# A change to a kernel

A Trainium2 kernel in Tile for eight cores. Each change is traced through the code before it is run; then its result is given, and at the end why.

## The inputs

From the reference program:

~~~python
kernel_name = 'mk_seq_postln_d1_jaxref_r4_a90ee1'
~~~

The reference program's inputs, by name, type and shape, before any split over the cores:

~~~text
L0_attn_x: bfloat16 [1, 4096, 512]
L0_attn_Wq: bfloat16 [2048, 512]
L0_attn_Wk: bfloat16 [512, 512]
L0_attn_Wv: bfloat16 [512, 512]
L0_attn_Wo: bfloat16 [512, 2048]
L0_ffn_SU_ug: bfloat16 [512]
L0_ffn_SU_dp: bfloat16 [2048]
L0_ffn_Wscale_ug: bfloat16 [4096]
L0_ffn_Wscale_dp: bfloat16 [512]
L0_ffn_W_up: bfloat16 [2048, 512]
L0_ffn_W_gate: bfloat16 [2048, 512]
L0_ffn_W_down: bfloat16 [512, 2048]
~~~

## The kernel

This version passes the check below.

~~~python
import numpy as np
import ml_dtypes
import concourse.bass as bass
import concourse.tile as tile
from concourse import mybir
BF = mybir.dt.bfloat16
F32 = mybir.dt.float32
ALU = mybir.AluOpType
ACT = mybir.ActivationFunctionType
ALL = ("core_a", "core_b", "hbm")
GROUP = [list(range(8))]
def input_shard_spec():
    return {
        "L0_attn_x": (None, ALL, None),
        "L0_attn_Wq": (ALL, None),
        "L0_attn_Wo": (None, ALL),
        "L0_ffn_Wscale_dp": (ALL,),
        "L0_ffn_W_up": (ALL, None),
        "L0_ffn_W_gate": (ALL, None),
        "L0_ffn_W_down": (ALL, None),
    }
def _hadamard(n):
    h = np.array([[1.0]])
    while h.shape[0] < n:
        h = np.block([[h, h], [h, -h]])
    return h
def _tables():
    bf = ml_dtypes.bfloat16
    ident = np.eye(128)
    h128 = _hadamard(128)
    t4 = np.kron(np.eye(32), _hadamard(4))
    t16 = np.kron(np.eye(8), _hadamard(16))
    kk = np.arange(128)
    mask = np.tile((kk[:, None] <= kk[None, :]).astype(np.float64), (1, 4))
    consts = np.concatenate([ident, h128, t4, t16, mask], axis=1).astype(bf)
    inv = 1.0 / 10000.0 ** (np.arange(0, 128, 2, dtype=np.float32) / 128)
    ang = np.arange(4096, dtype=np.float32)[:, None] * inv.astype(np.float32)
    cos = np.concatenate([np.cos(ang), np.cos(ang)], 1).T
    sin = np.concatenate([-np.sin(ang), np.sin(ang)], 1).T
    rope = np.stack([cos, sin], 1).reshape(128, 2, 8, 512).transpose(2, 0, 1, 3)
    rope = np.ascontiguousarray(rope).astype(bf)
    pre = np.zeros((8, 128, 7, 128))
    for r in range(8):
        for s in range(r):
            pre[r, :, s, :] = np.eye(128)
    return consts, rope, pre.astype(bf)
def kernel(tc, ins, outs):
    nc = tc.nc
    out = outs[0]
    consts_np, rope_np, pre_np = _tables()
    d_const = nc.inline_tensor(consts_np, "k_consts")
    d_rope = nc.inline_tensor(rope_np, "k_rope")
    d_pre = nc.inline_tensor(pre_np, "k_pre")
    pid = nc.sync.partition_id()
    x = ins["L0_attn_x"]
    EPS = 1e-6
    LN_EPS = 1e-5
    PE = mybir.EngineType.PE
    def after(inst, *deps, sync=True):
        cls = mybir.DependencyClass.Sync if sync else mybir.DependencyClass.NoSync
        for d in deps:
            tc.add_manual_dep(
                inst.ins, d.ins.name, mybir.DependencyInfo(cls, mybir.DependencyReason.DATA), reason="order"
            )
    from contextlib import ExitStack
    with ExitStack() as st:
        P = st.enter_context(tc.sbuf_pool(name="per", bufs=1))
        W2 = st.enter_context(tc.sbuf_pool(name="tmp", bufs=2))
        A3 = st.enter_context(tc.sbuf_pool(name="att", bufs=3))
        PS = st.enter_context(tc.psum_pool(name="ps", bufs=4))
        PS2 = st.enter_context(tc.psum_pool(name="ps2", bufs=2))
        def ptile(shape, dt, name):
            return P.tile(shape, dt, name=name)
        ident_t = ptile([128, 128], BF, "ident")
        consts = ptile([128, 896], BF, "consts")
        rope = ptile([128, 2, 512], BF, "rope")
        preI = ptile([128, 7, 128], BF, "preI")
        x_nat = ptile([128, 4, 512], BF, "x_nat")
        xT = ptile([128, 4, 512], BF, "xT")
        kfT = ptile([128, 4, 512], BF, "kfT")
        va = ptile([128, 4, 4, 130], BF, "va")
        Sj = ptile([128, 4, 4, 130], BF, "Sj")
        s_tot = ptile([128, 520], BF, "s_tot")
        kf = ptile([128, 4, 4, 128], BF, "kf")
        x1 = kf[:].rearrange("p a b c -> p a (b c)")
        x1T = xT
        neghalf = ptile([128, 1], F32, "neghalf")
        WQ = ptile([128, 8, 1024], BF, "WQ")
        WO = ptile([128, 8, 1024], BF, "WO")
        WUG = ptile([128, 8, 2048], BF, "WUG")
        WD = ptile([128, 8, 1024], BF, "WD")
        S_all = ptile([128, 8, 520], BF, "S_all")
        kvw = ptile([128, 16, 512], BF, "kvw")
        Yv = [WQ[:, :, 0:512], WQ[:, :, 512:1024], kvw[:, 0:8, :], kvw[:, 8:16, :]]
        nat52 = ptile([64, 128], BF, "nat52")
        fsc = ptile([128, 52], F32, "fsc")
        fcg = ptile([128, 16], F32, "fcg")
        fcu = ptile([128, 16], F32, "fcu")
        fsu = ptile([128, 4], F32, "fsu")
        q_cm = ExitStack()
        N = q_cm.enter_context(tc.sbuf_pool(name="nat", bufs=1))
        QT = q_cm.enter_context(tc.sbuf_pool(name="qtmp", bufs=4))
        wk_nat, wv_nat, wkT, wvT = (kvw[:, 4 * i : 4 * i + 4, :] for i in range(4))
        wq_nat = N.tile([128, 2, 512], BF, name="wq_nat")
        shq = N.tile([128, 1024], BF, name="shq")
        wo_nat = N.tile([128, 4, 256], BF, name="wo_nat")
        wu_nat = N.tile([128, 8, 128], BF, name="wu_nat")
        wg_nat = N.tile([128, 8, 128], BF, name="wg_nat")
        wd_nat = wq_nat[:].rearrange("p a (b c) -> p (a b) c", b=4)
        sho = shq
        shug = N.tile([128, 2048], BF, name="shug")
        shd = wo_nat[:].rearrange("p a b -> p (a b)")
        v_wd = N.tile([128, 64], BF, name="v_wd")
        cc = st.enter_context(
            tc.collective(
                replica_groups=GROUP,
                shared_outs=[t[:] for t in (WQ, WO, WUG, WD, S_all, kvw)],
                sems=9,
            )
        )
        sems = list(cc.sems)
        def gather(dst, src, sem, dep=()):
            inc = cc.remote_dma_broadcast_einops(dst, src, remote_sem=sem, repeat="R p f -> S p R f")
            for d in dep:
                after(cc.last_trigger, d)
            cc.wait_inc(sem, inc, acquire=[dst])
            return cc.last_trigger
        wsc = ins["L0_ffn_Wscale_ug"]
        def bcast(ap, n):
            return ap.rearrange("(o n) -> o n", o=1).broadcast_to([128, n])
        def flat_p(ap):
            return ap.rearrange("(c p) -> c p", p=128)
        nc.sync.dma_start(out=ident_t[:], in_=d_const[:, 0:128])
        nc.scalar.dma_start(out=wq_nat[:], in_=ins["L0_attn_Wq"].rearrange("(j p) f -> p j f", p=128))
        nc.sync.dma_start(out=x_nat[:], in_=x[0].rearrange("(j p) f -> p j f", p=128))
        nc.scalar.dma_start(out=wk_nat, in_=ins["L0_attn_Wk"].rearrange("(j p) f -> p j f", p=128))
        nc.sync.dma_start(out=rope[:], in_=d_rope[bass.ds(pid, 1)].rearrange("o p t f -> (o p) t f"))
        def load_wv():
            return nc.sync.dma_start(out=wv_nat, in_=ins["L0_attn_Wv"].rearrange("(j p) f -> p j f", p=128))
        def load_fold(t, n):
            flat = ins[n].rearrange("a (c p) -> (a c) p", p=128)
            nc.sync.dma_start(out=t, in_=flat.rearrange("(g q) p -> q g p", q=128))
        def load_late(i):
            if i == 0:
                nc.sync.dma_start(out=wo_nat[:], in_=ins["L0_attn_Wo"].rearrange("(j p) f -> p j f", p=128))
            elif i == 1:
                nc.sync.dma_start(out=consts[:], in_=d_const[:, 128:1024])
                nc.sync.dma_start(out=nat52[0:32, :], in_=flat_p(wsc[:]))
                nc.sync.dma_start(out=nat52[32:48, :], in_=flat_p(ins["L0_ffn_SU_dp"][:]))
                nc.sync.dma_start(out=nat52[48:52, :], in_=flat_p(ins["L0_ffn_SU_ug"][:]))
            elif i == 2:
                nc.sync.dma_start(out=preI[:], in_=d_pre[bass.ds(pid, 1)].rearrange("o p s e -> (o p) s e"))
                nc.sync.dma_start(out=v_wd[:], in_=bcast(ins["L0_ffn_Wscale_dp"][:], 64))
            elif i == 3:
                load_fold(wu_nat[:], "L0_ffn_W_up")
            elif i == 4:
                load_fold(wg_nat[:], "L0_ffn_W_gate")
            elif i == 5:
                load_fold(wd_nat, "L0_ffn_W_down")
        ident = ident_t[:]
        h128 = consts[:, 0:128]
        t4 = consts[:, 128:256]
        t16 = consts[:, 256:384]
        mask = consts[:, 384:896]
        cos = rope[:, 0, :]
        sin = rope[:, 1, :]
        nc.gpsimd.memset(va[:, :, :, 128:130], 1.0)
        nc.gpsimd.memset(neghalf[:], -0.5)
        def mm():
            return PS.tile([128, 512], F32, name="mm")
        def transpose_to(dst, blocks, eng):
            pt = PS.tile([128, 1024], BF, name="mm")
            for i, b in enumerate(blocks):
                nc.tensor.transpose(pt[:, i * 128 : (i + 1) * 128], b, ident)
            src = pt[:, : 128 * len(blocks)]
            return nc.vector.tensor_copy(dst, src) if eng == "v" else nc.scalar.copy(dst, src)
        st.enter_context(tc.manual_schedule(engines={PE, mybir.EngineType.SP}))
        for half in range(2):
            transpose_to(
                shq[:].rearrange("p (k r) -> p k r", k=4)[:, 2 * half : 2 * half + 2, :],
                [wq_nat[:, j, k * 128 : (k + 1) * 128] for k in (2 * half, 2 * half + 1) for j in range(2)],
                "sv"[half],
            )
        wq_sent = gather(WQ[:], shq[:], sems[0])
        def to_t(src, dst):
            r = []
            for half in range(2):
                ks = (2 * half, 2 * half + 1)
                r.append(
                    transpose_to(
                        dst[:, 2 * half : 2 * half + 2, :],
                        [src[:, j, k * 128 : (k + 1) * 128] for k in ks for j in range(4)],
                        "sv"[half],
                    )
                )
            return r
        to_t(x_nat, xT)
        after(load_wv(), wq_sent)
        to_t(wk_nat, wkT)
        late_i = [0]
        def feature_map(raw, dst, pool_cos):
            t1 = QT.tile([128, 2, 512], BF, name="t1")
            rot = QT.tile([128, 2, 512], BF, name="rot")
            cb = cos.unsqueeze(1).broadcast_to([128, 2, 512])
            sb = sin.unsqueeze(1).broadcast_to([128, 2, 512])
            nc.sync.dma_start(out=rot[0:64], in_=raw[64:128])
            swap = nc.sync.dma_start(out=rot[64:128], in_=raw[0:64])
            load_late(late_i[0])
            late_i[0] += 1
            (nc.gpsimd if pool_cos else nc.vector).tensor_tensor(t1[:], raw[:], cb, ALU.mult)
            nc.vector.tensor_tensor(rot[:], rot[:], sb, ALU.mult)
            nc.vector.tensor_tensor(t1[:], t1[:], rot[:], ALU.add)
            nc.scalar.activation(rot[:], t1[:], ACT.Exp)
            nc.gpsimd.tensor_scalar(raw[:], t1[:], 1.0, 1.0, ALU.mult, ALU.add)
            nc.vector.tensor_scalar(rot[:], rot[:], 1.0, None, ALU.min)
            nc.vector.tensor_tensor(dst, rot[:], raw[:], ALU.max)
            return swap
        for g in range(2):
            raw = QT.tile([128, 2, 512], BF, name="raw")
            for i in range(2):
                kv = 2 * g + i
                ps = mm()
                for k in range(4):
                    nc.tensor.matmul(
                        ps[:], wkT[:, k, kv * 128 : (kv + 1) * 128], xT[:, k, :], start=(k == 0), stop=(k == 3)
                    )
                nc.scalar.copy(raw[:, i, :], ps[:])
            feature_map(raw, kfT[:, 2 * g : 2 * g + 2, :], g == 1)
        def q_group(g, dst):
            raw = QT.tile([128, 2, 512], BF, name="raw")
            for i in range(2):
                h = 2 * g + i
                ps = mm()
                wq = WQ[:, h // 2, :].rearrange("p (k r) -> p k r", k=4)
                for k in range(4):
                    nc.tensor.matmul(
                        ps[:],
                        wq[:, k, (h % 2) * 128 : (h % 2 + 1) * 128],
                        xT[:, k, :],
                        start=(k == 0),
                        stop=(k == 3),
                    )
                nc.scalar.copy(raw[:, i, :], ps[:])
            return feature_map(raw, dst, g % 2 == 0 and g < 6)
        qf = ptile([128, 16, 512], BF, "qf")
        def qg(g):
            return q_group(g, qf[:, 2 * g : 2 * g + 2, :])
        def fold_a(w_nat, tm, half):
            p1 = mm()
            for g in range(4):
                nc.tensor.matmul(p1[:, g * 128 : (g + 1) * 128], w_nat[:, half * 4 + g, :], tm, start=True, stop=True)
            m = W2.tile([128, 512], BF, name="foldm")
            nc.scalar.copy(m[:], p1[:])
            return m
        def fold_b(m, evac, half):
            p2 = mm()
            nc.tensor.matmul(p2[:], h128, m[:], start=True, stop=True)
            evac(half, p2)
        def evac_ug(which):
            def f(half, p2):
                o = shug[:].rearrange("p (w c r) -> p w c r", w=2, c=4)[:, which, :, half * 128 : (half + 1) * 128]
                nc.scalar.copy(o, p2[:].rearrange("p (r c) -> p c r", c=4))
            return f
        def evac_d(half, p2):
            o = shd.rearrange("p (c o) -> p c o", c=16)[:, :, half * 32 : (half + 1) * 32]
            s = v_wd[:, half * 32 : (half + 1) * 32].unsqueeze(1).broadcast_to([128, 16, 32])
            nc.vector.tensor_tensor(o, p2[:].rearrange("p (o c) -> p c o", c=16), s, ALU.mult)
        folds = [(wu_nat, t4, evac_ug(0), h) for h in range(2)]
        folds += [(wg_nat, t4, evac_ug(1), h) for h in range(2)]
        folds += [(wd_nat, t16, evac_d, h) for h in range(2)]
        prev = []
        def fold(n):
            for _ in range(n):
                cur = None
                if folds:
                    w, tm, ev, h = folds.pop(0)
                    cur = (fold_a(w, tm, h), ev, h)
                if prev:
                    fold_b(*prev.pop())
                if cur is not None:
                    prev.append(cur)
        def transp_kf(jj):
            transpose_to(
                kf[:, 2 * jj : 2 * jj + 2, :, :].rearrange("p a b c -> p (a b c)"),
                [kfT[:, kv, j * 128 : (j + 1) * 128] for j in (2 * jj, 2 * jj + 1) for kv in range(4)],
                "sv"[jj],
            )
        stp = PS2.tile([128, 2, 512], F32, name="num")
        def local_state(j):
            for kv in range(4):
                nc.tensor.matmul(
                    stp[:, kv // 2, (kv % 2) * 256 : (kv % 2) * 256 + 130],
                    kf[:, j, kv, :],
                    va[:, j, kv, :],
                    start=(j == 0 and kv % 2 == 0),
                    stop=True,
                    skip_group_check=True,
                )
            sv = stp[:].rearrange("p b (t w) -> p (b t) w", w=256)[:, :, 0:130]
            if j < 3:
                nc.scalar.copy(Sj[:, j + 1], sv)
            else:
                nc.vector.tensor_copy(s_tot[:].rearrange("p (a b) -> p a b", a=4), sv)
        def v_proj():
            to_t(wv_nat, wvT)
            for j in range(4):
                ps = mm()
                for k in range(4):
                    nc.tensor.matmul(ps[:], xT[:, k, j * 128 : (j + 1) * 128], wvT[:, k, :], start=(k == 0), stop=(k == 3))
                nc.scalar.copy(va[:, j, :, 0:128], ps[:].rearrange("p (a b) -> p a b", a=4))
        qg(0)
        qg(1)
        v_proj()
        transpose_to(
            sho[:].rearrange("p (c o) -> p c o", c=2),
            [wo_nat[:, j, c * 128 : (c + 1) * 128] for c in range(2) for j in range(4)],
            "s",
        )
        qg(2)
        transp_kf(0)
        transp_kf(1)
        local_state(0)
        local_state(1)
        sw = qg(3)
        local_state(2)
        local_state(3)
        gather(S_all[:], s_tot[:], sems[1])
        wo_inc = 0
        def send_wo(i, dep):
            q = slice(i * 256, (i + 1) * 256)
            inc = cc.remote_dma_broadcast_einops(
                WO[:, :, q], sho[:, q], remote_sem=sems[2], repeat="R p f -> S p R f"
            )
            after(cc.last_trigger, dep)
            return inc
        wo_inc += send_wo(0, sw)
        pt = PS.tile([128, 1024], BF, name="mm")
        nc.tensor.transpose(pt[:, 0:52], nat52[0:52, :], ident[0:52, 0:52])
        nc.vector.tensor_copy(fsc[:], pt[:, 0:52])
        nc.gpsimd.tensor_scalar(fcg[:], fsc[:, 16:32], 0.5, 1.0, ALU.mult, ALU.mult)
        nc.gpsimd.tensor_tensor(fcu[:], fsc[:, 0:16], fsc[:, 16:32], ALU.mult)
        nc.gpsimd.tensor_tensor(fcu[:], fcu[:], fsc[:, 32:48], ALU.mult)
        nc.gpsimd.tensor_scalar(fcu[:], fcu[:], float(0.5 / np.sqrt(2048.0)), 1.0, ALU.mult, ALU.mult)
        nc.gpsimd.tensor_scalar(fsu[:], fsc[:, 48:52], float(1.0 / np.sqrt(512.0)), 1.0, ALU.mult, ALU.mult)
        wo_inc += send_wo(1, qg(4))
        wo_inc += send_wo(2, qg(5))
        sw = qg(6)
        pp = PS2.tile([128, 2, 512], F32, name="num")
        for b in range(2):
            for r in range(7):
                nc.tensor.matmul(
                    pp[:, b, 0:260], preI[:, r, :], S_all[:, r, b * 260 : (b + 1) * 260], start=(r == 0), stop=(r == 6)
                )
        ppv = pp[:, :, 0:260]
        sv = [Sj[:, j].rearrange("p (b a) w -> p b (a w)", b=2) for j in range(4)]
        nc.scalar.copy(sv[0], ppv)
        for j in range(1, 4):
            nc.vector.tensor_tensor(sv[j], ppv, sv[j], ALU.add)
        q_last = qg(7)
        wo_inc += send_wo(3, q_last)
        cc.wait_inc(sems[2], wo_inc, acquire=[WO[:]])
        def layernorm(ps, res, dst):
            s = W2.tile([128, 512], F32, name="ln_s")
            nc.vector.tensor_tensor(s[:], ps[:], res, ALU.add)
            bs = W2.tile([128, 6], F32, name="ln_bs")
            nc.vector.bn_stats(bs[:], s[:])
            mv = W2.tile([128, 2], F32, name="ln_mv")
            nc.vector.bn_aggr(mv[:], bs[:])
            rs = W2.tile([128, 1], F32, name="ln_rs")
            nc.vector.tensor_scalar(rs[:], mv[:, 1:2], LN_EPS, None, ALU.add)
            rs2 = W2.tile([128, 1], F32, name="ln_rs2")
            nc.gpsimd.tensor_tensor(rs2[:], rs[:], neghalf[:], ALU.pow)
            nc.vector.tensor_scalar(dst, s[:], mv[:, 0:1], rs2[:], ALU.subtract, ALU.mult)
        st_sc, st_num, st_nT, st_po = {}, {}, {}, {}
        def tsl(j):
            return slice(j * 128, (j + 1) * 128)
        def step_s(u):
            j, kv = divmod(u, 4)
            ps = mm()
            nc.tensor.matmul(ps[:], kfT[:, kv, tsl(j)], qf[:, 4 * kv : 4 * kv + 4, tsl(j)], start=True, stop=True)
            sc = A3.tile([128, 4, 128], BF, name="sc")
            nc.vector.tensor_tensor(sc[:].rearrange("p a b -> p (a b)"), ps[:], mask, ALU.mult)
            st_sc[u] = sc
        def step_n(u):
            j, kv = divmod(u, 4)
            sc = st_sc.pop(u)
            num = PS2.tile([128, 2, 512], F32, name="num")
            for i in range(4):
                o = num[:, i // 2, (i % 2) * 256 : (i % 2) * 256 + 129]
                nc.tensor.matmul(
                    o, qf[:, 4 * kv + i, tsl(j)], Sj[:, j, kv, 0:129], start=True, stop=False, skip_group_check=True
                )
                nc.tensor.matmul(o, sc[:, i, :], va[:, j, kv, 0:129], start=False, stop=True, skip_group_check=True)
            nv = num[:].rearrange("p b (t w) -> p (b t) w", w=256)
            rd = A3.tile([128, 4, 1], F32, name="rd")
            nc.vector.tensor_scalar(rd[:], nv[:, :, 128:129], EPS, None, ALU.add)
            rd2 = A3.tile([128, 4, 1], F32, name="rd2")
            nc.vector.reciprocal(rd2[:], rd[:])
            nm = A3.tile([128, 4, 128], BF, name="nm")
            if kv % 2:
                nc.vector.tensor_tensor(nm[:], nv[:, :, 0:128], rd2[:].broadcast_to([128, 4, 128]), ALU.mult)
            else:
                for i in range(4):
                    nc.scalar.activation(nm[:, i, :], nv[:, i, 0:128], ACT.Copy, scale=rd2[:, i, :])
            st_num[u] = nm
        def step_t(u):
            nm = st_num.pop(u)
            nT = A3.tile([128, 4, 128], BF, name="nT")
            transpose_to(nT[:].rearrange("p a b -> p (a b)"), [nm[:, i, :] for i in range(4)], "s")
            st_nT[u] = nT
        def step_w(u):
            j, kv = divmod(u, 4)
            nT = st_nT.pop(u)
            if kv == 0:
                st_po[j] = mm()
            po = st_po[j]
            for i in range(4):
                h = 4 * kv + i
                nc.tensor.matmul(
                    po[:],
                    nT[:, i, :],
                    WO[:, h // 2, (h % 2) * 512 : (h % 2 + 1) * 512],
                    start=(h == 0),
                    stop=(h == 15),
                )
            if kv == 3:
                layernorm(po, x_nat[:, j, :], x1[:, j, :])
        def step_x(j):
            pt = PS.tile([128, 8, 128], BF, name="mm")
            for k in range(4):
                nc.tensor.transpose(pt[:, k, 0:128], x1[:, j, k * 128 : (k + 1) * 128], ident)
            nc.vector.tensor_tensor(
                x1T[:, :, tsl(j)], pt[:, 0:4, :], fsu[:].unsqueeze(2).broadcast_to([128, 4, 128]), ALU.mult
            )
        for u in range(16 + 3):
            if u < 16:
                step_s(u)
            if 0 <= u - 1 < 16:
                step_n(u - 1)
            if 0 <= u - 2 < 16:
                step_t(u - 2)
            if 0 <= u - 3 < 16:
                step_w(u - 3)
            if 1 <= u <= 7:
                fold(1)
                if u == 5:
                    gather(WUG[:], shug[:], sems[3], dep=[q_last])
                elif u == 7:
                    gather(WD[:], shd, sems[4])
            if u >= 8 and (u - 8) % 4 == 0:
                step_x((u - 8) // 4)
        q_cm.close()
        F2 = st.enter_context(tc.sbuf_pool(name="ffn2", bufs=2, reuse_waits="tile"))
        hT = qf
        def gate_up(half, R):
            hs = slice(half * 256, (half + 1) * 256)
            wr = WUG[:, R, :].rearrange("p (w c r) -> p w c r", w=2, c=4)
            if R % 2:
                gu = [mm()[:].rearrange("p (b t) -> p b t", b=2) for _ in range(2)]
            else:
                gp = PS2.tile([128, 2, 2, 256], F32, name="num")
                gu = [gp[:, 0], gp[:, 1]]
            for which in (1, 0):
                for b in range(2):
                    for k in range(4):
                        nc.tensor.matmul(
                            gu[1 - which][:, b, :],
                            wr[:, which, k, b * 128 : (b + 1) * 128],
                            x1T[:, k, hs],
                            start=(k == 0),
                            stop=(k == 3),
                            skip_group_check=True,
                        )
            th = F2.tile([128, 2, 256], F32, name="th")
            for b in range(2):
                nc.scalar.activation(
                    th[:, b, :], gu[0][:, b, :], ACT.Tanh, scale=fcg[:, 2 * R + b : 2 * R + b + 1]
                )
            sg = F2.tile([128, 2, 256], BF, name="sg")
            nc.vector.scalar_tensor_tensor(sg[:], th[:], 1.0, gu[0], ALU.add, ALU.mult)
            for b in range(2):
                nc.vector.scalar_tensor_tensor(
                    hT[:, 2 * R + b, hs],
                    gu[1][:, b, :],
                    fcu[:, 2 * R + b : 2 * R + b + 1],
                    sg[:, b, :],
                    ALU.mult,
                    ALU.mult,
                )
        def down(j):
            pd = mm()
            for c in range(16):
                nc.tensor.matmul(
                    pd[:], hT[:, c, tsl(j)], WD[:, :, c * 64 : (c + 1) * 64], start=(c == 0), stop=(c == 15)
                )
            y = F2.tile([128, 512], BF, name="y")
            layernorm(pd, x1[:, j, :], y[:])
            inc = cc.remote_dma_broadcast_einops(Yv[j], y[:], remote_sem=sems[5 + j], repeat="R p f -> S p R f")
            cc.wait_inc(sems[5 + j], inc, acquire=[Yv[j]])
            ov = out[0].rearrange("(r j p) f -> j r p f", r=8, j=4)[j]
            nc.sync.dma_start(out=ov.rearrange("r p f -> p r f"), in_=Yv[j])
        for R in range(8):
            gate_up(0, R)
            if R == 1:
                step_x(3)
        gate_up(1, 0)
        gate_up(1, 1)
        down(0)
        down(1)
        for R in range(2, 8):
            gate_up(1, R)
        down(2)
        down(3)
~~~

## The check

Each version is built for the chip and then run in the instruction-level simulator with its race detector on. The run must end, and the outputs must be finite and agree with the reference within bounds. A version can fail by a data race, a semaphore race, a deadlock, NaN or inf, wrong values, a read of memory that it has not written, or a refusal by the build. The simulator fills memory that was never written with NaN and refuses most reads of bytes that still belong to an earlier tile. Tile gives a tile its slot at its first write; tiles of one tag take their slots in the order in which the code first writes them, while other ready work may be reordered; a deadlock over slots is found when the kernel is built. The race detector takes semaphore waits and drains, with what follows from them, as order. Queue order serves between TensorE's matmuls and transposes, except in the row-tile case below; on another engine it does not order a compute instruction's write after an earlier compute instruction's read, whatever the distance. It also counts as data races, when nothing orders them, two engines on one PSUM bank and 32-partition quadrant, reads included; two matmuls from different row tiles of one tiling mode into one bank and quadrant; and two Pool instructions in which different Q7 cores both read or both write the same 16 partitions, the cores being counted from each operand's start partition. A wait on an engine's compute instruction covers its earlier compute instructions. Most reads of SBUF or PSUM bytes last written under another tensor's name are refused, padding included.

## Change 1, to the kernel above

~~~diff
--- before.py
+++ after.py
@@ -55,7 +55,8 @@
     x = ins["L0_attn_x"]
     EPS = 1e-6
     LN_EPS = 1e-5
-    PE = mybir.EngineType.PE
+    ET = mybir.EngineType
+    ALL_ENG = {ET.PE, ET.SP, ET.Activation, ET.DVE, ET.Pool}
     def after(inst, *deps, sync=True):
         cls = mybir.DependencyClass.Sync if sync else mybir.DependencyClass.NoSync
         for d in deps:
@@ -97,7 +98,7 @@
         fcg = ptile([128, 16], F32, "fcg")
         fcu = ptile([128, 16], F32, "fcu")
         fsu = ptile([128, 4], F32, "fsu")
-        q_cm = ExitStack()
+        q_cm = st.enter_context(ExitStack())
         N = q_cm.enter_context(tc.sbuf_pool(name="nat", bufs=1))
         QT = q_cm.enter_context(tc.sbuf_pool(name="qtmp", bufs=4))
         wk_nat, wv_nat, wkT, wvT = (kvw[:, 4 * i : 4 * i + 4, :] for i in range(4))
@@ -174,7 +175,7 @@
                 nc.tensor.transpose(pt[:, i * 128 : (i + 1) * 128], b, ident)
             src = pt[:, : 128 * len(blocks)]
             return nc.vector.tensor_copy(dst, src) if eng == "v" else nc.scalar.copy(dst, src)
-        st.enter_context(tc.manual_schedule(engines={PE, mybir.EngineType.SP}))
+        st.enter_context(tc.manual_schedule(engines=ALL_ENG))
         for half in range(2):
             transpose_to(
                 shq[:].rearrange("p (k r) -> p k r", k=4)[:, 2 * half : 2 * half + 2, :],
@@ -197,54 +198,45 @@
         to_t(x_nat, xT)
         after(load_wv(), wq_sent)
         to_t(wk_nat, wkT)
+        qf = ptile([128, 16, 512], BF, "qf")
+        cb = cos.unsqueeze(1).broadcast_to([128, 2, 512])
+        sb = sin.unsqueeze(1).broadcast_to([128, 2, 512])
         late_i = [0]
-        def feature_map(raw, dst, pool_cos):
+        feat = []
+        def stage_a(hook=None):
+            g = len(feat)
+            raw = QT.tile([128, 2, 512], BF, name="raw")
+            for i in range(2):
+                ps = mm()
+                for k in range(4):
+                    if g < 2:
+                        w = wkT[:, k, (2 * g + i) * 128 : (2 * g + i + 1) * 128]
+                    else:
+                        w = WQ[:, g - 2, :].rearrange("p (k r) -> p k r", k=4)[:, k, i * 128 : (i + 1) * 128]
+                    nc.tensor.matmul(ps[:], w, xT[:, k, :], start=(k == 0), stop=(k == 3))
+                nc.scalar.copy(raw[:, i, :], ps[:])
+                if hook is not None:
+                    hook(i)
             t1 = QT.tile([128, 2, 512], BF, name="t1")
             rot = QT.tile([128, 2, 512], BF, name="rot")
-            cb = cos.unsqueeze(1).broadcast_to([128, 2, 512])
-            sb = sin.unsqueeze(1).broadcast_to([128, 2, 512])
             nc.sync.dma_start(out=rot[0:64], in_=raw[64:128])
             swap = nc.sync.dma_start(out=rot[64:128], in_=raw[0:64])
             load_late(late_i[0])
             late_i[0] += 1
-            (nc.gpsimd if pool_cos else nc.vector).tensor_tensor(t1[:], raw[:], cb, ALU.mult)
+            (nc.gpsimd if g in (1, 2, 4, 6) else nc.vector).tensor_tensor(t1[:], raw[:], cb, ALU.mult)
+            feat.append((raw, t1, rot))
+            return swap
+        def stage_b(g):
+            raw, t1, rot = feat[g]
             nc.vector.tensor_tensor(rot[:], rot[:], sb, ALU.mult)
             nc.vector.tensor_tensor(t1[:], t1[:], rot[:], ALU.add)
             nc.scalar.activation(rot[:], t1[:], ACT.Exp)
             nc.gpsimd.tensor_scalar(raw[:], t1[:], 1.0, 1.0, ALU.mult, ALU.add)
+        def stage_c(g):
+            raw, t1, rot = feat[g]
+            dst = kfT[:, 2 * g : 2 * g + 2, :] if g < 2 else qf[:, 2 * g - 4 : 2 * g - 2, :]
             nc.vector.tensor_scalar(rot[:], rot[:], 1.0, None, ALU.min)
             nc.vector.tensor_tensor(dst, rot[:], raw[:], ALU.max)
-            return swap
-        for g in range(2):
-            raw = QT.tile([128, 2, 512], BF, name="raw")
-            for i in range(2):
-                kv = 2 * g + i
-                ps = mm()
-                for k in range(4):
-                    nc.tensor.matmul(
-                        ps[:], wkT[:, k, kv * 128 : (kv + 1) * 128], xT[:, k, :], start=(k == 0), stop=(k == 3)
-                    )
-                nc.scalar.copy(raw[:, i, :], ps[:])
-            feature_map(raw, kfT[:, 2 * g : 2 * g + 2, :], g == 1)
-        def q_group(g, dst):
-            raw = QT.tile([128, 2, 512], BF, name="raw")
-            for i in range(2):
-                h = 2 * g + i
-                ps = mm()
-                wq = WQ[:, h // 2, :].rearrange("p (k r) -> p k r", k=4)
-                for k in range(4):
-                    nc.tensor.matmul(
-                        ps[:],
-                        wq[:, k, (h % 2) * 128 : (h % 2 + 1) * 128],
-                        xT[:, k, :],
-                        start=(k == 0),
-                        stop=(k == 3),
-                    )
-                nc.scalar.copy(raw[:, i, :], ps[:])
-            return feature_map(raw, dst, g % 2 == 0 and g < 6)
-        qf = ptile([128, 16, 512], BF, "qf")
-        def qg(g):
-            return q_group(g, qf[:, 2 * g : 2 * g + 2, :])
         def fold_a(w_nat, tm, half):
             p1 = mm()
             for g in range(4):
@@ -308,32 +300,38 @@
                 for k in range(4):
                     nc.tensor.matmul(ps[:], xT[:, k, j * 128 : (j + 1) * 128], wvT[:, k, :], start=(k == 0), stop=(k == 3))
                 nc.scalar.copy(va[:, j, :, 0:128], ps[:].rearrange("p (a b) -> p a b", a=4))
-        qg(0)
-        qg(1)
+        wo_inc = [0]
+        def send_wo(i):
+            q = slice(i * 256, (i + 1) * 256)
+            wo_inc[0] += cc.remote_dma_broadcast_einops(
+                WO[:, :, q], sho[:, q], remote_sem=sems[2], repeat="R p f -> S p R f"
+            )
+        stage_a()
+        stage_a()
+        stage_b(0)
+        stage_a()
+        stage_b(1)
+        stage_c(0)
         v_proj()
+        stage_b(2)
+        stage_c(1)
+        stage_a()
+        transp_kf(0)
+        transp_kf(1)
+        stage_b(3)
+        stage_c(2)
+        stage_a(hook=lambda i: local_state(i))
         transpose_to(
             sho[:].rearrange("p (c o) -> p c o", c=2),
             [wo_nat[:, j, c * 128 : (c + 1) * 128] for c in range(2) for j in range(4)],
             "s",
         )
-        qg(2)
-        transp_kf(0)
-        transp_kf(1)
-        local_state(0)
-        local_state(1)
-        sw = qg(3)
-        local_state(2)
-        local_state(3)
+        stage_b(4)
+        stage_c(3)
+        stage_a(hook=lambda i: local_state(2 + i))
         gather(S_all[:], s_tot[:], sems[1])
-        wo_inc = 0
-        def send_wo(i, dep):
-            q = slice(i * 256, (i + 1) * 256)
-            inc = cc.remote_dma_broadcast_einops(
-                WO[:, :, q], sho[:, q], remote_sem=sems[2], repeat="R p f -> S p R f"
-            )
-            after(cc.last_trigger, dep)
-            return inc
-        wo_inc += send_wo(0, sw)
+        stage_b(5)
+        stage_c(4)
         pt = PS.tile([128, 1024], BF, name="mm")
         nc.tensor.transpose(pt[:, 0:52], nat52[0:52, :], ident[0:52, 0:52])
         nc.vector.tensor_copy(fsc[:], pt[:, 0:52])
@@ -342,9 +340,15 @@
         nc.gpsimd.tensor_tensor(fcu[:], fcu[:], fsc[:, 32:48], ALU.mult)
         nc.gpsimd.tensor_scalar(fcu[:], fcu[:], float(0.5 / np.sqrt(2048.0)), 1.0, ALU.mult, ALU.mult)
         nc.gpsimd.tensor_scalar(fsu[:], fsc[:, 48:52], float(1.0 / np.sqrt(512.0)), 1.0, ALU.mult, ALU.mult)
-        wo_inc += send_wo(1, qg(4))
-        wo_inc += send_wo(2, qg(5))
-        sw = qg(6)
+        stage_a()
+        stage_b(6)
+        stage_c(5)
+        send_wo(0)
+        stage_a()
+        stage_b(7)
+        stage_c(6)
+        send_wo(1)
+        stage_a()
         pp = PS2.tile([128, 2, 512], F32, name="num")
         for b in range(2):
             for r in range(7):
@@ -353,12 +357,14 @@
                 )
         ppv = pp[:, :, 0:260]
         sv = [Sj[:, j].rearrange("p (b a) w -> p b (a w)", b=2) for j in range(4)]
+        stage_b(8)
+        stage_c(7)
+        send_wo(2)
+        q_last = stage_a()
         nc.scalar.copy(sv[0], ppv)
+        stage_c(8)
         for j in range(1, 4):
             nc.vector.tensor_tensor(sv[j], ppv, sv[j], ALU.add)
-        q_last = qg(7)
-        wo_inc += send_wo(3, q_last)
-        cc.wait_inc(sems[2], wo_inc, acquire=[WO[:]])
         def layernorm(ps, res, dst):
             s = W2.tile([128, 512], F32, name="ln_s")
             nc.vector.tensor_tensor(s[:], ps[:], res, ALU.add)
@@ -370,7 +376,9 @@
             nc.vector.tensor_scalar(rs[:], mv[:, 1:2], LN_EPS, None, ALU.add)
             rs2 = W2.tile([128, 1], F32, name="ln_rs2")
             nc.gpsimd.tensor_tensor(rs2[:], rs[:], neghalf[:], ALU.pow)
-            nc.vector.tensor_scalar(dst, s[:], mv[:, 0:1], rs2[:], ALU.subtract, ALU.mult)
+            def finish():
+                nc.vector.tensor_scalar(dst, s[:], mv[:, 0:1], rs2[:], ALU.subtract, ALU.mult)
+            return finish
         st_sc, st_num, st_nT, st_po = {}, {}, {}, {}
         def tsl(j):
             return slice(j * 128, (j + 1) * 128)
@@ -424,7 +432,8 @@
                     stop=(h == 15),
                 )
             if kv == 3:
-                layernorm(po, x_nat[:, j, :], x1[:, j, :])
+                return layernorm(po, x_nat[:, j, :], x1[:, j, :])
+            return None
         def step_x(j):
             pt = PS.tile([128, 8, 128], BF, name="mm")
             for k in range(4):
@@ -432,25 +441,6 @@
             nc.vector.tensor_tensor(
                 x1T[:, :, tsl(j)], pt[:, 0:4, :], fsu[:].unsqueeze(2).broadcast_to([128, 4, 128]), ALU.mult
             )
-        for u in range(16 + 3):
-            if u < 16:
-                step_s(u)
-            if 0 <= u - 1 < 16:
-                step_n(u - 1)
-            if 0 <= u - 2 < 16:
-                step_t(u - 2)
-            if 0 <= u - 3 < 16:
-                step_w(u - 3)
-            if 1 <= u <= 7:
-                fold(1)
-                if u == 5:
-                    gather(WUG[:], shug[:], sems[3], dep=[q_last])
-                elif u == 7:
-                    gather(WD[:], shd, sems[4])
-            if u >= 8 and (u - 8) % 4 == 0:
-                step_x((u - 8) // 4)
-        q_cm.close()
-        F2 = st.enter_context(tc.sbuf_pool(name="ffn2", bufs=2, reuse_waits="tile"))
         hT = qf
         def gate_up(half, R):
             hs = slice(half * 256, (half + 1) * 256)
@@ -471,13 +461,13 @@
                             stop=(k == 3),
                             skip_group_check=True,
                         )
-            th = F2.tile([128, 2, 256], F32, name="th")
+            th = QT.tile([128, 2, 256], F32, name="t1")
             for b in range(2):
                 nc.scalar.activation(
                     th[:, b, :], gu[0][:, b, :], ACT.Tanh, scale=fcg[:, 2 * R + b : 2 * R + b + 1]
                 )
-            sg = F2.tile([128, 2, 256], BF, name="sg")
-            nc.vector.scalar_tensor_tensor(sg[:], th[:], 1.0, gu[0], ALU.add, ALU.mult)
+            sg = QT.tile([128, 1024], BF, name="raw")[:, 0:512].rearrange("p (a b) -> p a b", a=2)
+            nc.vector.scalar_tensor_tensor(sg, th[:], 1.0, gu[0], ALU.add, ALU.mult)
             for b in range(2):
                 nc.vector.scalar_tensor_tensor(
                     hT[:, 2 * R + b, hs],
@@ -493,21 +483,58 @@
                 nc.tensor.matmul(
                     pd[:], hT[:, c, tsl(j)], WD[:, :, c * 64 : (c + 1) * 64], start=(c == 0), stop=(c == 15)
                 )
-            y = F2.tile([128, 512], BF, name="y")
-            layernorm(pd, x1[:, j, :], y[:])
-            inc = cc.remote_dma_broadcast_einops(Yv[j], y[:], remote_sem=sems[5 + j], repeat="R p f -> S p R f")
-            cc.wait_inc(sems[5 + j], inc, acquire=[Yv[j]])
-            ov = out[0].rearrange("(r j p) f -> j r p f", r=8, j=4)[j]
-            nc.sync.dma_start(out=ov.rearrange("r p f -> p r f"), in_=Yv[j])
-        for R in range(8):
+            y = QT.tile([128, 1024], BF, name="rot")[:, 0:512]
+            ln = layernorm(pd, x1[:, j, :], y)
+            def fin():
+                ln()
+                inc = cc.remote_dma_broadcast_einops(Yv[j], y, remote_sem=sems[5 + j], repeat="R p f -> S p R f")
+                cc.wait_inc(sems[5 + j], inc, acquire=[Yv[j]])
+                ov = out[0].rearrange("(r j p) f -> j r p f", r=8, j=4)[j]
+                nc.sync.dma_start(out=ov.rearrange("r p f -> p r f"), in_=Yv[j])
+            return fin
+        ln_fin = None
+        for u in range(16 + 3):
+            if u < 16:
+                step_s(u)
+            if u == 0:
+                stage_b(9)
+                send_wo(3)
+                cc.wait_inc(sems[2], wo_inc[0], acquire=[WO[:]])
+            if 0 <= u - 1 < 16:
+                step_n(u - 1)
+            if u == 0:
+                stage_c(9)
+            if ln_fin is not None:
+                ln_fin()
+                ln_fin = None
+            if 0 <= u - 2 < 16:
+                step_t(u - 2)
+            if 0 <= u - 3 < 16:
+                ln_fin = step_w(u - 3)
+            if 1 <= u <= 7:
+                fold(1)
+                if u == 5:
+                    gather(WUG[:], shug[:], sems[3])
+                elif u == 7:
+                    gather(WD[:], shd, sems[4])
+            if u >= 8 and (u - 8) % 4 == 0:
+                step_x((u - 8) // 4)
+            if u >= 16:
+                gate_up(0, u - 16)
+        ln_fin()
+        gate_up(0, 3)
+        step_x(3)
+        for R in range(4, 8):
             gate_up(0, R)
-            if R == 1:
-                step_x(3)
         gate_up(1, 0)
         gate_up(1, 1)
-        down(0)
-        down(1)
-        for R in range(2, 8):
+        fin = down(0)
+        gate_up(1, 2)
+        fin()
+        fin = down(1)
+        gate_up(1, 3)
+        fin()
+        for R in range(4, 8):
             gate_up(1, R)
-        down(2)
-        down(3)
+        down(2)()
+        down(3)()
~~~

### Trace

1. Diff in order:
- `ALL_ENG` replaces `{PE, SP}` in `manual_schedule`, so all five engines follow written order.
- `q_cm` is entered on `st`; its close and pool `F2` go.
- `feature_map`, `q_group` and `qg` become `stage_a/b/c` with list `feat` (QT tags raw, t1, rot, 4 slots each).
- `local_state` runs from hooks (PSUM tag num).
- `send_wo` loses its `after` edge, and the WUG gather loses `dep=[q_last]` (`sems[2]`, `sems[3]`).
- `layernorm` returns `finish`; `step_w` and `down` pass it on (tags ln_*).
- `th`, `sg`, `y` move to QT tags t1, raw, rot.
- The u-loop moves down, gains `stage_b(9)`, `stage_c(9)` and `gate_up(0, u-16)`; the tail is reordered.

2. Names and lifetimes. `PE` was used only in the `manual_schedule` call. `q_cm` sits on `st` after PS2 and before `cc`, so it unwinds after `cc`, in stack order. F2 disappears and N and QT stay at the size they already had at the old peak, so space does not grow.

3. Is each stage called the right number of times? `stage_a` calls: 0, 1, 2; 3 after `stage_c(1)`; 4 and 5 with hooks; 6; 7; 8; 9 as `q_last`. That is ten, with `stage_b` 0..9 and `stage_c` 0..9 each once. For g=2, `WQ[:, 0, :]` with column i equals old h=0,1; for g=9, `WQ[:, 7, :]` and `qf[:, 14:16]`. Pool cos on g in (1, 2, 4, 6) equals the old K group 1 and Q groups 0, 2, 4. `load_late` sees 0..9 and acts on 0..5 as before.

4. With every engine in written order, data dependencies point backward; a cycle needs a slot whose last reader is written after the new tile's first write. QT: `stage_a` 4 needs slot 0, and `stage_c(0)` is earlier. `stage_a` 6 needs group 2; `stage_c(2)` precedes `stage_a` 4. `stage_a` 9 needs group 5; `stage_c(5)` precedes `stage_a` 7. No slot cycle there.

5. Do moved reads come after their writers? `transp_kf` follows `stage_c(0)` and `stage_c(1)`, which write all of kfT. `local_state(0)` follows `v_proj` and both transposes. wo_nat is loaded in `stage_a` 0, before the sho transposes; nat52 in `stage_a` 1; preI in `stage_a` 2. `step_s(0)` at u=0 reads qf heads 0..3 from stages 2 and 3. u=2 reads heads 8..11 from 6 and 7. u=3 reads heads 12..15 from 8 and 9, and `stage_c(9)` is at u=0. All writers precede.

6. Does the hook break the PSUM accumulation in `stp`? Hook 0 of `stage_a` 4 runs `local_state(0)` with `start` on kv 0 and 2, one per bank; kv 1 and 3 find cleared bits and overwrite, as the Trainium skill page on PSUM states for a matmul without `first_mm`. The interleaved projection matmuls are in PS banks, not this tile's. j=1..3 keep their order, the Sj copies are tracked reads of `stp`, and `s_tot` is filled before `gather(S_all...)`. `pp` takes the other num slot; its readers, `nc.scalar.copy(sv[0], ppv)` and three adds, all precede `step_n(0)`.

7. Tag mm with four slots. `po` lives from `step_w` kv=0 to kv=3. At u=17, po for j=3 is held while `gate_up(0,1)` takes two: three live. At u=5, po for j=0 is held beside p1 and p2, each evacuated in place. No fourth live tile blocks. Tag num: `gate_up(0,0)` at u=16 comes after `step_n(15)` has written its readers. In A3, sc, nm and nT are each read one trip later, inside three slots.

8. Deferred layernorm. `step_w(3)` is at u=6, `ln_fin` at u=7, `step_x(0)` at u=8. `step_w(11)` is u=14, finish u=15, `step_x(2)` u=16. `step_w(15)` at u=18 is finished right after the loop, ahead of `step_x(3)`. The next layernorm is four trips later, so two ln slots suffice. Trips 16 and 17 return None without losing a pending finish, since `ln_fin` is called before reassignment. `dst` is now the AP `y`, bound per call, and `fin` closes over its own j.

9. Can early `gate_up(0, R)` read or overwrite too soon? It reads x1T columns 0:256, written by `step_x(0)` at u=8 and `step_x(1)` at u=12. It writes qf tokens 0:256, whose last readers are `step_s(7)` and `step_n(7)` at u=7 and u=8. gate_up(1,*) follows `step_x(2)`, `step_x(3)` and `step_n(15)`. x1T overwrites xT only after `stage_a` 9.

10. QT reuse. t1: 2×512×2 = 2048 bytes against th 2×256×4 = 2048. raw and rot are requested as 1024 bf16, 2048 bytes, and only columns 0:512 are written and read, so no stale bytes are touched. Does `sg`, written by VectorE over a raw slot last read by VectorE, race? The slot release waits on accessors; `rd` in A3 is a DVE-written, DVE-read tile under the same default pool rule. y takes four distinct rot slots.

11. Were the removed edges needed? Each remote send still reads `sho[:, q]` or shug as a tracked source. shug completes at fold u=5 (b3) and the gather is written after it; shd completes at u=7. Destinations WO and WUG have no earlier user. Yv[0..1] land in WQ: a peer sends y only after receiving this core's WD, which waits on VectorE's evacuation of a PE product later than `stage_a` 9. The Trainium skill page on TensorE states that matmuls complete in program order, so the WQ reads are over. kvw is covered likewise.

12. Semaphores: `wo_inc[0]` sums four sends before one `wait_inc` at u=0, ahead of WO's first read at u=3. Each core sends before it waits, so no cross-core cycle shows. Which engine carries the wait is not printed.

13. Nothing found fails. The riskiest access is `gate_up` writing hT over qf at u=16, closed by `step_n(7)` at u=8; next is slot order under full manual scheduling, closed by step 4 and step 7. The forecast is a pass, with residual doubt in the unprinted collective waits.

Verdict before the run: it passes the check (chance of passing: 77 in 100).

### Result

The version passed the check.

## Why change 1 passed

A near version was refused by the build:

~~~text
ValueError: Not enough space for pool "ffn2" with 8 kb per partition, max_allocated=0 in MemoryType.SB. There was 2.59375 kb per partition left
Pool allocated at kernel.py:444
~~~

From that version to this one:

~~~diff
--- before.py
+++ after.py
@@ -442,5 +442,4 @@
                 x1T[:, :, tsl(j)], pt[:, 0:4, :], fsu[:].unsqueeze(2).broadcast_to([128, 4, 128]), ALU.mult
             )
-        F2 = st.enter_context(tc.sbuf_pool(name="ffn2", bufs=2))
         hT = qf
         def gate_up(half, R):
@@ -463,11 +462,11 @@
                             skip_group_check=True,
                         )
-            th = F2.tile([128, 2, 256], F32, name="th")
+            th = QT.tile([128, 2, 256], F32, name="t1")
             for b in range(2):
                 nc.scalar.activation(
                     th[:, b, :], gu[0][:, b, :], ACT.Tanh, scale=fcg[:, 2 * R + b : 2 * R + b + 1]
                 )
-            sg = F2.tile([128, 2, 256], BF, name="sg")
-            nc.vector.scalar_tensor_tensor(sg[:], th[:], 1.0, gu[0], ALU.add, ALU.mult)
+            sg = QT.tile([128, 1024], BF, name="raw")[:, 0:512].rearrange("p (a b) -> p a b", a=2)
+            nc.vector.scalar_tensor_tensor(sg, th[:], 1.0, gu[0], ALU.add, ALU.mult)
             for b in range(2):
                 nc.vector.scalar_tensor_tensor(
@@ -485,9 +484,9 @@
                     pd[:], hT[:, c, tsl(j)], WD[:, :, c * 64 : (c + 1) * 64], start=(c == 0), stop=(c == 15)
                 )
-            y = F2.tile([128, 512], BF, name="y")
-            ln = layernorm(pd, x1[:, j, :], y[:])
+            y = QT.tile([128, 1024], BF, name="rot")[:, 0:512]
+            ln = layernorm(pd, x1[:, j, :], y)
             def fin():
                 ln()
-                inc = cc.remote_dma_broadcast_einops(Yv[j], y[:], remote_sem=sems[5 + j], repeat="R p f -> S p R f")
+                inc = cc.remote_dma_broadcast_einops(Yv[j], y, remote_sem=sems[5 + j], repeat="R p f -> S p R f")
                 cc.wait_inc(sems[5 + j], inc, acquire=[Yv[j]])
                 ov = out[0].rearrange("(r j p) f -> j r p f", r=8, j=4)[j]
~~~

The easiest place to break was on-chip space. The old kernel ran `q_cm.close()` before it opened `ffn2`, so that pool could use the bytes of `nat` and `qtmp`. The change enters `q_cm` on `st`, and both pools now live to the end.

The near version still opened `F2`. It needs two slots each of `th` (2048 bytes), `sg` (1024) and `y` (1024), 8192 bytes in all. That is the 8 kb of the message, against 2.59375 kb left. The rule comes from the message: a new pool must fit beside the pools still open.

The passing version opens no pool. `th` takes tag `t1`, `sg` takes `raw` and `y` takes `rot`. Each request is 2048 bytes per partition, the size of the existing slots, so `qtmp` does not grow. Only columns 0:512 of `sg` and `y` are written and read.

Reuse is also safe in time. The four slots of each tag last hold groups 6 to 9, and the last, `stage_c(9)`, is written at u=0. The first `gate_up` comes at u=16, so no slot waits on a later reader. The four `y` tiles take four different `rot` slots.

The trace in hindsight. The forecast was right. Steps 2 and 10 decided it: no space growth, and FFN tiles of 2048 bytes in existing slots. Step 4's slot order held on recount. Step 10 closed the `sg` reuse partly by analogy with `rd`, under a pool rule that is not printed. Step 12 rested on an unprinted point, "Which engine carries the wait is not printed". By default no engine does: `wait_inc` only declares the count, and later uses of `WO` wait for it. That settles step 13's "residual doubt in the unprinted collective waits". The pass also settles the slot-deadlock doubt under the full manual schedule.

To carry over. When a change keeps a pool open that used to be closed before a later pool, add the later pool's bytes to what is still held. If its tiles move into old tags instead, check that each fits the slot size and that the slot's last reader is written before the tile's first write.
